# A change to a kernel

A Trainium2 kernel in Tile. Each change is traced through the code before it is run; then its result is given, and at the end why.

## The inputs

The reference program's inputs, by name, type and shape:

~~~text
L0_attn_hidden_states: float32 [4, 1024, 256]
L0_attn_queries: float32 [4, 64, 256]
L0_attn_combiners: float32 [4, 256, 64]
L0_ffn_W1: float32 [8, 256, 1024]
L0_ffn_b1: float32 [8, 1024]
L0_ffn_W2: float32 [8, 1024, 256]
L0_ffn_b2: float32 [8, 256]
L0_ffn_Wr: float32 [256, 8]
L0_ffn_br: float32 [8]
L0_c: float32 [4, 256]
L0_wmod: float32 [256, 1536]
L1_attn_w0: float32 [256, 1024]
L1_attn_w1: float32 [1024, 256]
L1_attn_w2: float32 [256, 1024]
L1_ffn_router_w: float32 [8, 256]
L1_ffn_expert_weights: float32 [8, 256, 256]
L1_c: float32 [4, 256]
L1_wmod: float32 [256, 1536]
~~~

## The kernel

This version passes the check below. Parts that the changes do not touch are left out, as marked.

~~~python
from contextlib import ExitStack
import concourse.bass as bass
import concourse.tile as tile
from concourse import mybir
from concourse.masks import make_identity
from concourse._compat import with_exitstack
F32 = mybir.dt.float32
F16 = mybir.dt.float16
I32 = mybir.dt.int32
AF = mybir.ActivationFunctionType
ALU = mybir.AluOpType
AX = mybir.AxisListType
EngineType = mybir.EngineType
ORDERED = {EngineType.PE, EngineType.Activation, EngineType.DVE, EngineType.Pool}
PSUM = bass.MemoryType.PSUM
DRAM = bass.MemoryType.DRAM
P = 128
B, S, D = 4, 1024, 256
NC = S // P
KD = D // P
E = 8
H = 1024
# ... lines 23 to 25 left out
NEVER = float(1 << 20)
LATE = 11
SPARE = 3
# ... lines 29 to 34 stand in the diff
    LATENCY, PATIENCE, GRACE = 0.12, 0.4, 0.3
    def __init__(self, rings=(), **room):
        self.room, self.rings, self.pieces = room, rings, []
    def slot(self, kind):
        return [kind, 0, False]
    def __call__(self, engine, us, do, after=(), holds=(), rank=0.0, at=0.0, lag=0.0):
        for slot in holds:
# ... lines 42 to 44 left out
    def run(self):
        room = dict(self.room)
        ring = {kind: [] for kind in self.rings}
        begun, ended, free, held = {}, {}, {}, []
        left = sorted(range(len(self.pieces)), key=lambda i: (self.pieces[i][5], i))
        t = 0.0
        while left:
            for entry in sorted(held):
                if entry[0] <= t:
# ... lines 54 to 56 left out
                    if not slot[1] and slot[0] in ring:
                        slots = ring[slot[0]]
# ... lines 59 to 98 left out
            if left:
# ... lines 100 to 108 left out
                assert later, "pieces wait for each other"
# ... lines 110 to 136 left out
):
    nc = tc.nc
    const = ctx.enter_context(tc.tile_pool(name="const", bufs=1))
    small = ctx.enter_context(tc.tile_pool(name="small", bufs=2))
    dram = ctx.enter_context(tc.tile_pool(name="dram", bufs=1, space=DRAM))
    poolW = tc.tile_pool(name="poolW", bufs=1, side="right")
    pw = poolW.__enter__()
    ps_1 = ctx.enter_context(tc.tile_pool(name="ps_1", bufs=3, space=PSUM))
    ps_2 = ctx.enter_context(tc.tile_pool(name="ps_2", bufs=2, space=PSUM))
    ps_m = ctx.enter_context(tc.tile_pool(name="ps_m", bufs=3, space=PSUM))
    def psum(pool, shape, name):
        tag = {id(ps_1): "p1", id(ps_2): "p2", id(ps_m): "pm"}[id(pool)]
        t = pool.tile([P, 512], F32, tag=tag, name=name)
        n = 1
        for s in shape[1:]:
            n *= s
        v = t[: shape[0], :n]
        if len(shape) == 3:
            v = v.rearrange("p (a b) -> p a b", b=shape[2])
        return v
# ... lines 157 to 186 left out
    for b in range(B):
# ... lines 188 to 193 left out
        if b == 1:
# ... lines 195 to 199 left out
                (rw_sb[:, :, :E], rwT),
            ):
# ... lines 202 to 208 stand in the diff
    nc.gpsimd.memset(ones, 1.0)
    rank = const.tile([P, E], F32, name="rank")
    for e in range(E):
        nc.gpsimd.memset(rank[:, e : e + 1], float(E - e))
    ones16 = const.tile([P, P], F16, name="ones16")
    nc.gpsimd.memset(ones16, 1.0)
    upto16 = const.tile([P, P], F16, name="upto16")
    past16 = const.tile([P, P], F16, name="past16")
    for dst, sign, op in ((upto16, 1, ALU.is_ge), (past16, -1, ALU.is_gt)):
        nc.gpsimd.affine_select(
# ... lines 219 to 222 left out
            base=0,
# ... lines 224 to 226 left out
    def iota(name, pattern, shape, base=0, mult=0, mask=None, pool=const):
        i = pa.tile(shape, I32, name=f"{name}_i", bufs=1)
        nc.gpsimd.iota(i, pattern=pattern, base=base, channel_multiplier=mult)
        if mask is not None:
            nc.vector.tensor_scalar(i, i, mask, None, ALU.bitwise_and)
        f = pool.tile(shape, F32, name=name, bufs=1)
# ... lines 233 to 238 stand in the diff
    expert_p = iota("expert_p", [[0, 1]], [P, 1], mult=1, mask=E - 1)
    same = iota("same", [[1, P]], [P, P], base=P, mult=-1, mask=E - 1, pool=pa)
    same16 = const.tile([P, P], F16, name="same16")
    nc.vector.tensor_scalar(same16, same, 0.0, None, ALU.is_equal)
    below16 = const.tile([P, P], F16, name="below16")
    nc.gpsimd.affine_select(
# ... lines 245 to 248 left out
        base=0,
# ... lines 250 to 257 left out
    def mod_rows(sT, w, at, n):
        pr = psum(ps_2, [B, n], "pm_mod")
# ... lines 260 to 269 left out
        shape = [src.shape[0], src.shape[1]]
# ... lines 271 to 283 left out
    def gather(dst, table, index, bound=None):
        return nc.gpsimd.indirect_dma_start(
            out=dst,
            out_offset=None,
            in_=table,
            in_offset=bass.IndirectOffsetOnAxis(ap=index, axis=0),
            bounds_check=bound,
            oob_is_err=False,
        )
    def plain(i):
        return getattr(i, "ins", i)
    class Pairs:
        def __init__(self, pool, scratch, name, n):
            def t(shape, dt, what, of=pool):
                return of.tile(shape, dt, name=f"{name}_{what}", bufs=1)
            self.n, self.J, self.name = n, blocks_of(n), name
            self.part = min(n, P // E)
            self.halves = n // self.part
            self.K = self.part * E
# ... lines 303 to 310 stand in the diff
            self.more = t([P, self.halves, P + 1], F16, "more")
            nc.vector.memset(self.more[:, :, P : P + 1], 1.0)
            self.limit = t([P, self.halves, self.J], F32, "limit")
            self.nth = t([P, self.J], F32, "nth")
            self.both = t([P, n + 1, E], F16, "both")
# ... lines 316 to 318 left out
        def route(self, scratch, logits, bias, at, k, step=1):
            cut = slice(at, at + (k - 1) * step + 1, step)
            one = self.one[:, :, cut, :]
            shape = [P, k, E]
            def t(tag):
                return scratch.tile(shape, F32, tag=f"r{k}_{tag}", name=f"r_{tag}", bufs=2)
# ... lines 325 to 330 left out
            for i in range(2):
                m = self.best[:, i, cut]
                nc.vector.tensor_reduce(m, left, AX.X, ALU.max)
                hit = t("hit")
                nc.vector.tensor_tensor(
                    hit, left, m.unsqueeze(2).to_broadcast(shape), ALU.is_equal
                )
# ... lines 338 to 344 stand in the diff
                )
                if i == 0:
                    rest = t("rest")
                    nc.vector.scalar_tensor_tensor(
                        rest, one[:, 0, :, :], -1e30, left, ALU.mult, ALU.add
                    )
                    left = rest
            both = self.both[:, at + 1 : at + (k - 1) * step + 2 : step, :]
            nc.vector.tensor_tensor(both, one[:, 0, :, :], one[:, 1, :, :], ALU.add)
        def turn(self, pool, h):
            at = h * self.part
            mine = self.both[:, at + 1 : at + self.part + 1, :]
# ... lines 357 to 370 left out
        def bases(self, pool):
            K = self.K
            pt = psum(pool, [K, self.halves], "pm_bases")
            for h in range(self.halves):
                for q in range(h + 1):
                    nc.tensor.matmul(
                        pt[:, h : h + 1],
                        lhsT=(below16 if q == h else same16)[:K, :K],
                        rhs=self.pairs[:K, q, :1],
                        start=(q == 0),
                        stop=(q == h),
                    )
# ... lines 383 to 417 stand in the diff
                nc.tensor.matmul(
                    self.pt,
                    lhsT=self.pairs[: self.K, h, :],
                    rhs=same16[: self.K, :E],
# ... lines 422 to 424 left out
        def staged(self, pool, scratch):
            def t(shape, what):
                return pool.tile(shape, F32, name=f"{self.name}_{what}", bufs=1)
# ... lines 428 to 432 left out
            R = 2 * E
# ... lines 434 to 439 left out
            self.which = scratch.tile([P, R], F32, name="g_which", bufs=1)
# ... lines 441 to 462 left out
            def t(shape, what, dt=F32):
                return scratch.tile(shape, dt, tag=f"g_{what}", name=f"g_{what}", bufs=1)
# ... lines 465 to 520 left out
            def t(shape, what, dt=F32):
                return scratch.tile(shape, dt, tag=f"g_{what}", name=f"g_{what}", bufs=1)
# ... lines 523 to 551 left out
            def t(what):
                return scratch.tile([P, J], F32, tag=f"g_{what}", name=f"g_{what}", bufs=1)
# ... lines 554 to 570 left out
        def list_weights(self, scratch):
            J, pb = self.J, self.pb
            def t(shape, what, dt=F32):
                return scratch.tile(shape, dt, tag=f"g_{what}", name=f"g_{what}", bufs=1)
# ... lines 575 to 578 left out
            nc.vector.tensor_scalar(
                wrow, expert[:, 2:], float(P), lane, ALU.mult, ALU.add
            )
            same = t([P, J], "same")
            nc.vector.tensor_tensor(same, expert[:, 2:], expert[:, :J], ALU.is_equal)
# ... lines 584 to 592 stand in the diff
                [P, self.halves, P], F16, tag="g_reached", name="g_reached", bufs=3
            )
            for h in range(self.halves):
                nc.vector.tensor_scalar(
                    reached[: self.K, h, :],
# ... lines 598 to 614 left out
        def find(self, scratch, pc, j):
# ... lines 616 to 626 left out
            nc.vector.scalar_tensor_tensor(
                self.row[:, j : j + 1], pc[:, P : P + 1], float(P), hits, ALU.mult, ALU.add
# ... lines 629 to 636 stand in the diff
            nc.vector.tensor_tensor(d, self.best[:, 0, :], self.best[:, 1, :], ALU.subtract)
# ... lines 638 to 693 stand in the diff
    gds, mds = [
# ... lines 695 to 697 left out
    for t in (*gds, *mds):
# ... lines 699 to 707 stand in the diff
    plan = Plan(p1=3, p2=2, pm=3, xn1=5, h1T=2, xn2=6, h2T=2, t1=1)
    PE, ACT, DVE, POOL = "PE", "ACT", "DVE", "POOL"
    tiles = {}
    def busy(us, cols=4 * P):
        pb = psum(ps_1, [P, 4 * P], "pm_busy")
# ... lines 713 to 716 left out
    def kept_busy(us, after, rank, at=0.0):
        ps = plan.slot("p1")
        return plan(PE, us, lambda: busy(us), after=after, holds=[ps], rank=rank, at=at)
    def mods_by_feature(which, column, at):
        ps = plan.slot("p1")
# ... lines 722 to 745 left out
        ps = plan.slot("p2")
        def mm():
            tiles["gate", i] = mod_rows(sT0, wm0, column * D, D)
# ... lines 749 to 752 left out
            lambda: gate_of(gate_rows[:, i, :], tiles["gate", i], pa),
# ... lines 754 to 757 left out
    def normalised(b, cs, key, slot, after, rank, at=0.0):
# ... lines 759 to 840 left out
                pb = tiles["pb", key, i] = psum(ps_m, [P, 2, D], "pm_b")
# ... lines 842 to 858 left out
    FIRSTS, SECONDS, SPLIT = [0.0, 1.27, 2.12, 2.24], [1.14, 3.78, 2.27, 3.07], 3
    def first_half(b, arrival):
        rank = FIRSTS[b]
        held = plan.slot("h1T")
        hT = buffer(("h1T", b), "h1T", [P, KD, NC, P])
        whole, slots = [], []
# ... lines 865 to 884 left out
        ps, gd, md = plan.slot("p1"), gds[b % 2], mds[b % 2]
# ... lines 886 to 913 left out
        before = [of_batch[b - 2]["t1"]] if b >= 2 else []
        d = plan(DVE, 0.6, diagonal, after=[*m, *before], holds=[ps], rank=rank - 0.3)
        ps, t1s = plan.slot("p1"), plan.slot("t1")
# ... lines 917 to 931 left out
        ps = plan.slot("p1")
# ... lines 933 to 951 left out
        before = of_batch[b - 2]["out"] if b >= 2 else []
# ... lines 953 to 961 left out
    def second_half(b):
        rank = SECONDS[b]
        hT, held, md = of_batch[b]["hT"], of_batch[b]["h1T"], mds[b % 2]
        outs, sums = [], {}
# ... lines 966 to 988 left out
        routed = [range(2)] if b != SPLIT else [range(1), range(1, 2)]
# ... lines 990 to 1019 left out
        for gs in routed:
# ... lines 1021 to 1024 left out
            d = plan(
                DVE,
                0.24 * 14 + 0.16 * 4 if k == NC else 0.22 * 14,
                route,
                after=[ready[g][0] for g in gs],
                holds=[ready[gs[-1]][1]],
                rank=rank - 0.2,
# ... lines 1032 to 1043 stand in the diff
                    )
                plan("SP", 4.0, store, after=back, holds=[slot], rank=rank)
    ps = plan.slot("p1")
    plan(PE, 6.5, lambda: busy(5.0), holds=[ps], at=0.5, rank=-5.0)
# ... lines 1048 to 1066 left out
        ps = plan.slot("p1")
# ... lines 1068 to 1081 left out
        ps = plan.slot("p2")
# ... lines 1083 to 1097 left out
        plan(ACT, 0.8, out_, after=[m], holds=[ps], rank=20.0)
    ps = plan.slot("p1")
# ... lines 1100 to 1110 left out
        after=[m2],
        holds=[ps2],
        rank=-0.9,
    )
    ps = plan.slot("p1")
# ... lines 1116 to 1119 left out
    for j in range(AHEAD):
        ps = plan.slot("p1")
# ... lines 1122 to 1127 left out
        first = -1.0 + 0.1 * j
        r = plan(DVE, 0.5, reach, after=[d], rank=first)
        m = plan(PE, 0.25, look, after=[r], holds=[ps], rank=first)
        plan(DVE, 0.6, find, after=[m], holds=[ps], rank=first)
# ... lines 1132 to 1135 left out
    l1 = ctx.enter_context(tc.tile_pool(name="l1", bufs=1))
# ... lines 1137 to 1140 left out
    SHA, SCA, GA, SHB, SCB, GB = range(6)
    mods1 = [l1.tile([P, B, D], F32, name=f"mod{i}") for i in range(6)]
    groups = [Pairs(l1, l1, "ga", 4 * B), Pairs(l1, l1, "gb", 3 * B)]
    mod_rows1 = dram.tile([B, 6, D], F32, name="mod_rows1")
# ... lines 1145 to 1154 stand in the diff
        pm=3,
        yg1=3,
# ... lines 1157 to 1161 left out
        hf=10,
        xg=4,
        xT=3,
        y=3,
        reached=3,
        diff=2,
        step=2,
        ln=3,
        rx=2,
        hid=2,
    )
    RINGS = tuple(room1)
    SP = "SP"
    made = {}
    home = {"yg1": early, "h1": early, "hT1": early, "tiny": early}
    def buf(kind, shape):
        return (home[kind] if kind in home else late).tile(
            shape, F32, tag=kind, name=kind, bufs=room1[kind]
# ... lines 1180 to 1201 stand in the diff
                    nc.scalar.mul(t, t, g.w[:, 0, s : s + 1])
                else:
                    nc.scalar.activation(
                        t, t, AF.Identity, bias=bias[:, s : s + 1], scale=g.w[:, 0, s : s + 1]
                    )
            def second(b=b, s=s):
                t = made[key, c, b]
                nc.vector.scalar_tensor_tensor(
                    t[:, 0, :], t[:, 1, :], g.w[:, 1, s : s + 1], t[:, 0, :], ALU.mult, ALU.add
                )
# ... lines 1212 to 1220 stand in the diff
        slot, slotT = plan.slot(f"h{kind}"), plan.slot(f"hT{kind}")
        sh, sc = mods
        lns = {part[0]: plan.slot("ln") for part in parts}
        last, hs = [], []
        for part in parts:
# ... lines 1226 to 1302 left out
        ts = []
# ... lines 1304 to 1347 left out
    def rectified(j, hid, p1, m4):
        for i in range(4):
            m = 4 * m4 + i
            nc.scalar.activation(
# ... lines 1352 to 1354 left out
                bias=w1buf[j % 2][:, KD * H + m : KD * H + m + 1],
            )
    def values(j, hid):
        w2 = w2buf[j % 2]
        p2 = psum(ps_2, [P, D], "p2_y")
        for m in range(KH):
            nc.tensor.matmul(
                p2,
                lhsT=hid[:, m, :],
                rhs=w2[:, m * D : (m + 1) * D],
                start=(m == 0),
                stop=(m == KH - 1),
            )
        return p2
    def biased(j, p2):
# ... lines 1370 to 1377 stand in the diff
    for k in range(KD):
        loads += [(a[:, k, :], w[k * P : (k + 1) * P, :]) for a, w in ((a0, fw0), (a2, fw2))]
    for k in range(2):
        cut = slice(4 * k, 4 * k + 4)
        loads.append((a1[:, cut, :], fw1.rearrange("(k p) d -> p k d", p=P)[:, cut, :]))
    loads += [(mods1[i], mod_rows1[:, i, :].partition_broadcast(P)) for i in range(6)]
    loads += [
        (
            ew[:, e : e + 2, :, :].rearrange("p e k o -> p e (k o)"),
            ew_in[e * P : (e + 2) * P, :].rearrange("(e p) f -> p e f", p=P),
        )
# ... lines 1389 to 1412 stand in the diff
            reached = g0.reach(work, j + AHEAD)
            new = new_hidden()
# ... lines 1415 to 1423 stand in the diff
    of_block = {}
    def late_block(j):
        key = ("b", j)
        last, two = of_block.get(j - 1, {}), of_block.get(j - 2, {})
        at = float(j - turning)
        if j > turning:
            w1 = [
                plan(
# ... lines 1432 to 1436 left out
                    lag=4.5,
# ... lines 1438 to 1441 left out
        w2 = plan(
# ... lines 1443 to 1447 left out
            lag=4.5 if j < passed - 2 else 0.0,
# ... lines 1449 to 1468 left out
        rows = []
        if j + 2 < passed:
            rows = [
                plan(
# ... lines 1473 to 1477 left out
                    lag=1.5,
                )
            ]
            of_block["rows", j + 2] = rows
        ps, xTs, hids = plan.slot("pm"), plan.slot("xT"), plan.slot("hid")
        def turn():
# ... lines 1484 to 1492 stand in the diff
        hs, rs = [d, *w1], []
# ... lines 1494 to 1503 left out
        of_block[j] = {"t": [t], "hids": hids, "rs": [*rs, w2]}
    def late_values(j, hids, after):
        key = ("b", j)
        at = float(j - turning)
        p2, ys = plan.slot("p2"), plan.slot("y")
# ... lines 1509 to 1524 stand in the diff
        tc.mark_branch_hint_location("late", "LikelyTaken", [EngineType.PE])
        tc.add_manual_dep(
            nc.cur_bb.bb.instructions[-1],
            before.name,
            mybir.DependencyInfo(mybir.DependencyClass.NoSync, mybir.DependencyReason.DATA),
# ... lines 1530 to 1542 left out
    o = of_block[passed - 1]
    late_values(passed - 1, o["hids"], o["rs"])
    firsts = {}
    for c in range(FIRST // B):
        sums = combine(
# ... lines 1548 to 1560 stand in the diff
        )
    with ExitStack() as ordered:
        ordered.enter_context(tc.manual_schedule(engines=ORDERED | {EngineType.SP}))
        filled = nc.values_load(g0.filled[:1, :1], min_val=0, max_val=g0.J)
        plan.run()
    with tc.If(filled > passed, preferred_fallthrough_block=True, label="late"):
        for j in range(passed, g0.J):
            g0.find(work, g0.look(ps_m, g0.reach(work, j)), j)
            g0.fetch(xgbuf[j % 4], h_rows, j)
        for j in range(passed, g0.J):
            weights_in(j)
            weights_out(j)
            xT = rows_turned(turn_rows(j))
# ... lines 1574 to 1580 stand in the diff
    plan = Plan(rings=RINGS, **room1)
    home["tiny"] = late
    decays = {0: ones[:, :1]}
    ew_flat = ew.rearrange("p e k o -> p (e k o)")
    def fast(c, slot, slotT, ts, before):
        key = ("f", c)
        hids = []
        for m in range(KH):
# ... lines 1589 to 1628 left out
            hids.append((d, hf))
# ... lines 1630 to 1636 stand in the diff
                    if half == 0:
                        made[key, "p2", b] = psum(ps_2, [P, D], "p2_f")
                    for m in range(4 * half, 4 * half + 4):
                        nc.tensor.matmul(
                            made[key, "p2", b],
# ... lines 1642 to 1694 left out
        ps = plan.slot("pm")
# ... lines 1696 to 1709 left out
    def routed(g, c, at, slotT, ts, rank):
        key = ("m", c)
        ps = plan.slot("pm")
        last = []
        for half in range(2):
            def mm(half=half):
                if half == 0:
                    made[key, "pl"] = psum(ps_m, [P, B, ROUTER], "pm_l")
                for b in (2 * half, 2 * half + 1):
                    for k in range(KD):
                        nc.tensor.matmul(
                            made[key, "pl"][:, b, :],
                            lhsT=made["n2", c, "hT"][:, k, b, :],
                            rhs=rw_sb[:, k, :],
                            start=(k == 0),
                            stop=(k == KD - 1),
                        )
            last = [
                plan(PE, 0.95, mm, after=[*ts, *last], holds=[ps, slotT], rank=rank)
            ]
        def route():
            g.route(late, made[key, "pl"][:, :, :E], None, at, B)
        def exponents():
            x = made[key, "x"] = tiny([P, B, E + 1], "rx")
            best = g.best[:, :, at : at + B]
            nc.vector.tensor_tensor(
                x[:, :, :E],
                made[key, "pl"][:, :, :E],
                best[:, 0, :].unsqueeze(2).to_broadcast([P, B, E]),
                ALU.subtract,
            )
            nc.vector.tensor_tensor(
                x[:, :, E : E + 1],
                best[:, 1, :].unsqueeze(2),
                best[:, 0, :].unsqueeze(2),
                ALU.subtract,
            )
        def tanh():
            nc.scalar.activation(made[key, "x"], made[key, "x"], AF.Tanh, scale=0.5)
        rx = plan.slot("rx")
        d = plan(DVE, 2.9, route, after=last, holds=[ps], rank=rank - 0.1)
        x = plan(DVE, 0.4, exponents, after=[d], holds=[ps, rx], rank=rank - 0.05)
        x = plan(ACT, 0.3, tanh, after=[x], holds=[rx], rank=rank)
        return d, (x, rx)
    def shares(g, c, at, vb, x, rank):
        key = ("m", c)
# ... lines 1756 to 1778 left out
        return plan(DVE, 2.2, do, after=[x[0]], holds=[x[1]], rank=rank)
    def moved(us, after, rank, holds=(), lag=1.2):
        return plan("DMA", us, lambda: None, after=after, holds=holds, rank=rank, lag=lag)
    def closed(g, after, rank):
        key = g.name
        ps = plan.slot("pm")
        def turn():
# ... lines 1786 to 1793 stand in the diff
        )
        ps = plan.slot("pm")
        m = plan(PE, 0.15, lambda: g.total(ps_m), after=[t], holds=[ps], rank=rank)
        d = plan(DVE, 2.3, lambda: g.close(late), after=[m], holds=[ps], rank=rank)
        ps = plan.slot("pm")
        m = plan(PE, 0.15, bases, after=[t], holds=[ps], rank=rank)
        b = plan(
            ACT, 0.2, lambda: g.based(made[key, "bases"]), after=[m], holds=[ps], rank=rank
        )
        ps = plan.slot("pm")
# ... lines 1804 to 1822 stand in the diff
            made[key, "reached"] = g.reach(late, j)
        def count_():
            made[key, "counts"] = g.look(ps_m, made[key, "reached"])
# ... lines 1826 to 1828 left out
        f = plan(
            DVE,
            0.6,
            lambda: g.find(late, made[key, "counts"], j),
            after=[m],
            holds=[look],
            rank=rank - 0.4,
# ... lines 1836 to 1842 stand in the diff
                g.wrow[:1, j : j + 1], min_val=0, max_val=(E - 1) * KD * D
            )
            pt = made[key, "pt"] = psum(ps_m, [P, KD, P], "pm_x")
            for k in range(KD):
                nc.tensor.transpose(
                    pt[:, k, :], made[key, "xg"][:, k * P : (k + 1) * P], ident
                )
        def turned_():
            made[key, "xT"] = buf("xT", [P, KD, P])
# ... lines 1852 to 1857 stand in the diff
        def mm():
            made[key, "p2"] = psum(ps_2, [P, D], "p2_e")
# ... lines 1860 to 1867 left out
        def out_():
# ... lines 1869 to 1878 stand in the diff
        g = last_pairs
# ... lines 1880 to 1893 left out
        for b in range(B):
            last, st = [], plan.slot("step")
            for j in range(E // 2):
# ... lines 1897 to 1930 left out
                last = [
                    plan(
                        DVE,
                        0.95,
# ... lines 1935 to 1941 stand in the diff
                sum_, xs = made[key, "sum", b], x_sb[:, c, b, :]
                nc.vector.tensor_tensor(sum_, sum_, mods1[GB][:, b, :], ALU.mult)
                nc.vector.tensor_tensor(xs, xs, sum_, ALU.add)
            def store(b=b):
                nc.sync.dma_start(out[b, c * P : (c + 1) * P, :], x_sb[:, c, b, :])
            f = plan(DVE, 0.9, done, after=last, holds=[st], rank=rank + 0.1 * b)
# ... lines 1948 to 1960 stand in the diff
            plan("BEFORE", 0.0, lambda: None, holds=[slot, slotT], rank=-9.0)
        else:
            sums = combine(
# ... lines 1964 to 1970 stand in the diff
                gb0,
# ... lines 1972 to 1975 left out
            slot, slotT, hs, ts = normal(
                ("n1", c), c, "1", [[d] for d in sums], (SHA, SCA), c - 1.2, [range(B)]
            )
# ... lines 1979 to 2013 stand in the diff
                    base + span * j / g.J,
                )
                for j in range(g.J)
            ]
            for q in range(first, c + 1):
                done = combine(
# ... lines 2020 to 2032 stand in the diff
                        out[:, q * P : (q + 1) * P, :].rearrange("b p d -> p b d"),
                        x_sb[:, q, :, :],
                    )
                plan(SP, 0.1, store, after=done, rank=(6.4, 8.2)[which] + 0.2 * (q - first))
    with tc.manual_schedule(engines=ORDERED | {EngineType.SP}):
        plan.run()
def kernel(**inputs):
# ... lines 2040 to 2045 left out
    def rows(a):
# ... lines 2047 to 2076 left out
    given, args = {}, []
# ... lines 2078 to 2087 left out
~~~

## The check

Each version is built for the chip and then run in the instruction-level simulator with its race detector on. The run must end, and the outputs must be finite and agree with the reference within bounds. A version can fail by a data race, a semaphore race, a deadlock, NaN or inf, wrong values, a read of memory that it has not written, or a refusal by the build. The simulator fills memory that was never written with NaN and refuses most reads of bytes that still belong to an earlier tile. Tile gives a tile its slot at its first write; tiles of one tag take their slots in the order in which the code first writes them, while other ready work may be reordered; a deadlock over slots is found when the kernel is built. The race detector takes semaphore waits and drains, with what follows from them, as order. Queue order serves between TensorE's matmuls and transposes, except in the row-tile case below; on another engine it does not order a compute instruction's write after an earlier compute instruction's read, whatever the distance. It also counts as data races, when nothing orders them, two engines on one PSUM bank and 32-partition quadrant, reads included; two matmuls from different row tiles of one tiling mode into one bank and quadrant; and two Pool instructions in which different Q7 cores both read or both write the same 16 partitions, the cores being counted from each operand's start partition. A wait on an engine's compute instruction covers its earlier compute instructions. Most reads of SBUF or PSUM bytes last written under another tensor's name are refused, padding included.

## Change 1, to the kernel above

~~~diff
--- before.py
+++ after.py
@@ -29,6 +29,7 @@
 FIRST = 8
 ROUTER = 64
 AHEAD = 3
+DX = D + 2
 W1ROW = KD * H + KH
 W2ROW = KH * D + D
 class Plan:
@@ -202,7 +203,7 @@
                 nc.sync.dma_start(dst, src)
     w1buf = [pw.tile([P, W1ROW], F32, name=f"w1_{i}") for i in range(2)]
     w2buf = [pw.tile([P, W2ROW], F32, name=f"w2_{i}") for i in range(2)]
-    xgbuf = [pw.tile([P, D], F32, name=f"xg_{i}") for i in range(4)]
+    xgbuf = [pw.tile([P, DX], F32, name=f"xg_{i}") for i in range(4)]
     ident = const.tile([P, P], F32, name="ident")
     make_identity(nc, ident)
     ones = const.tile([P, P], F32, name="ones")
@@ -233,6 +234,7 @@
         nc.gpsimd.tensor_copy(f, i)
         return f
     lane = iota("lane", [[0, 1]], [P, 1], mult=1)
+    twice = iota("twice", [[2 * P, NC * B]], [P, NC * B], mult=2)
     count = iota("count", [[1, P]], [P, P])
     count16 = const.tile([P, P], F16, name="count16")
     nc.gpsimd.tensor_copy(count16, count)
@@ -303,8 +305,11 @@
             self.one = t([P, 2, n, E], F16, "one")
             self.best = t([P, 2, n], F32, "best")
             self.w = t([P, 2, n], F32, "w")
-            self.pos = t([P, 2, n], F32, "pos")
-            self.slot = t([P, 2, n], I32, "slot")
+            self.meta = t([P, n, 2], F32, "meta")
+            nc.vector.tensor_copy(self.meta[:, :, 1], twice[:, :n])
+            self.beyond = t([P, 2], F32, "beyond")
+            nc.vector.memset(self.beyond, float(2 * n * P))
+            self.code = t([P, self.J], F32, "code")
             self.row = t([P, self.J], I32, "row")
             self.wrow = t([P, self.J], I32, "wrow")
             self.start = t([P, E], F32, "start")
@@ -338,7 +343,12 @@
                 nc.vector.tensor_tensor(
                     hit, hit, rank.unsqueeze(1).to_broadcast(shape), ALU.mult
                 )
-                first = scratch.tile([P, k], F32, tag=f"r{k}_first", name="r_first", bufs=2)
+                if i == 0:
+                    first = self.meta[:, cut, 0]
+                else:
+                    first = scratch.tile(
+                        [P, k], F32, tag=f"r{k}_first", name="r_first", bufs=2
+                    )
                 nc.vector.tensor_reduce(first, hit, AX.X, ALU.max)
                 nc.vector.tensor_tensor(
                     one[:, i, :, :], hit, first.unsqueeze(2).to_broadcast(shape), ALU.is_equal
@@ -383,35 +393,6 @@
             return pt
         def based(self, pt):
             nc.scalar.copy(self.base[: self.K], pt)
-        def ranks(self, pool):
-            K, part = self.K, self.part
-            pr = psum(pool, [P, self.n, E], "pm_rank")
-            for h in range(self.halves):
-                cut = slice(h * part, (h + 1) * part)
-                nc.tensor.matmul(
-                    pr[:, cut, :],
-                    lhsT=upto16,
-                    rhs=self.both[:, h * part + 1 : (h + 1) * part + 1, :],
-                    start=True,
-                    stop=False,
-                )
-                for q in range(h + 1):
-                    nc.tensor.matmul(
-                        pr[:, cut, :],
-                        lhsT=self.pairs[:K, q, :],
-                        rhs=(below16 if q == h else same16)[:K, :K],
-                        start=False,
-                        stop=(q == h),
-                    )
-            return pr
-        def places(self, scratch, pr):
-            n = self.n
-            r = scratch.tile([P, 2 * n, E], F32, tag="g_mine", name="r_r", bufs=1)
-            r = r.rearrange("p (i k) e -> p i k e", i=2)
-            nc.vector.tensor_tensor(
-                r, self.one, pr.unsqueeze(1).to_broadcast([P, 2, n, E]), ALU.mult
-            )
-            nc.vector.tensor_reduce(self.pos, r, AX.X, ALU.add)
         def total(self, pool):
             self.pt = psum(pool, [P, E], "pm_total")
             for h in range(self.halves):
@@ -584,9 +565,15 @@
             nc.vector.scalar_tensor_tensor(
                 self.wrow, same, NEVER, wrow, ALU.mult, ALU.add
             )
+            nc.vector.tensor_scalar(
+                self.code, self.pb[:, 0, :], -1.0, float(E), ALU.mult, ALU.add
+            )
         def list_experts(self):
             nc.vector.tensor_scalar(
                 self.wrow, self.pb[:, 0, :], float(KD * D), None, ALU.mult
+            )
+            nc.vector.tensor_scalar(
+                self.code, self.pb[:, 0, :], -1.0, float(E), ALU.mult, ALU.add
             )
         def reach(self, scratch, j):
             reached = scratch.tile(
@@ -629,8 +616,30 @@
             )
         def fetch(self, dst, rows, j):
             gather(dst, rows, self.row[:, j : j + 1])
+        def aim(self, scratch, xg, j):
+            dest = scratch.tile([P, 1], I32, tag="g_dest", name="g_dest", bufs=6)
+            nc.vector.scalar_tensor_tensor(
+                dest,
+                xg[:, D : D + 1],
+                self.code[:, j : j + 1],
+                xg[:, D + 1 : D + 2],
+                ALU.not_equal,
+                ALU.add,
+            )
+            return dest
+        def put(self, table, dest, y):
+            return plain(
+                nc.gpsimd.indirect_dma_start(
+                    out=table,
+                    out_offset=bass.IndirectOffsetOnAxis(ap=dest, axis=0),
+                    in_=y,
+                    in_offset=None,
+                    bounds_check=2 * self.n * P - 1,
+                    oob_is_err=False,
+                )
+            )
         def weights(self, scratch):
-            n, up1, origin = self.n, self.up1, self.origin
+            n = self.n
             def t(shape, what, dt=F32):
                 return scratch.tile(shape, dt, tag=f"g_{what}", name=f"g_{what}", bufs=1)
             d = t([P, n], "d")
@@ -638,56 +647,24 @@
             nc.scalar.activation(d, d, AF.Tanh, scale=0.5)
             for i, sign in ((0, 0.5), (1, -0.5)):
                 nc.vector.tensor_scalar(self.w[:, i, :], d, sign, 0.5, ALU.mult, ALU.add)
-            start = t([P, E], "start1")
-            nc.vector.memset(start[:, E - 1 :], 0.0)
-            nc.vector.tensor_copy(start[:, : E - 1], origin[:, 1:E])
-            own = t([P, E], "own_n")
-            nc.vector.tensor_tensor(own, up1[:, 1:], up1[:, :E], ALU.subtract)
-            jump = t([P, E], "jump")
-            nc.vector.tensor_tensor(jump, origin[:, E:], start, ALU.subtract)
-            one = self.one.rearrange("p i n e -> p (i n) e")
-            of = []
-            for what, by in (("at", start), ("own", own), ("jump", jump)):
-                yield
-                mine = t([P, 2 * n, E], "mine")
-                nc.vector.tensor_tensor(
-                    mine, one, by.unsqueeze(1).to_broadcast([P, 2 * n, E]), ALU.mult
-                )
-                yield
-                r = t([P, 2 * n], f"of_{what}")
-                nc.vector.tensor_reduce(r, mine, AX.X, ALU.add)
-                of.append(r)
-            yield
-            at, own, jump = of
-            pos = self.pos.rearrange("p i n -> p (i n)")
-            nc.vector.scalar_tensor_tensor(own, own, float(P), pos, ALU.mult, ALU.is_lt)
-            nc.vector.tensor_tensor(own, own, jump, ALU.mult)
-            nc.vector.tensor_tensor(at, at, own, ALU.add)
-            nc.vector.tensor_scalar(at, at, float(P), -1.0, ALU.mult, ALU.add)
-            nc.vector.tensor_tensor(
-                self.slot.rearrange("p i n -> p (i n)"), at, pos, ALU.add
-            )
-        def slots(self, scratch):
-            n = self.n
-            def t(shape, what, dt=F32):
-                return scratch.tile(shape, dt, tag=f"g_{what}", name=f"g_{what}", bufs=1)
-            move = t([P, E], "move")
-            nc.vector.tensor_scalar(move, self.start, float(P), -1.0, ALU.mult, ALU.add)
-            mine = t([P, 2 * n, E], "mine")
-            nc.vector.tensor_tensor(
-                mine,
-                self.one.rearrange("p i n e -> p (i n) e"),
-                move.unsqueeze(1).to_broadcast([P, 2 * n, E]),
-                ALU.mult,
-            )
-            slot = t([P, 2 * n], "slotf")
-            nc.vector.tensor_reduce(slot, mine, AX.X, ALU.add)
-            nc.vector.tensor_tensor(
-                self.slot.rearrange("p i n -> p (i n)"),
-                slot,
-                self.pos.rearrange("p i n -> p (i n)"),
-                ALU.add,
-            )
+    puts = {}
+    def put(name, *args):
+        ins = groups_of[name].put(values_of[name], *args)
+        for others in (name, f"{name} read"):
+            tc.declare_no_dep(ins, group=others, reason="other places")
+        tc.add_to_no_dep_group(name, ins)
+        puts.setdefault(name, []).append(ins.name)
+    def behind(ins, names):
+        for n in names:
+            tc.add_manual_dep(
+                ins,
+                n,
+                mybir.DependencyInfo(
+                    mybir.DependencyClass.Sync, mybir.DependencyReason.DATA
+                ),
+                reason="every pair has its values",
+            )
+    groups_of, values_of = {}, {}
     modT = const.tile([P, 4, B, KD], F32, name="modT")
     gates0 = dram.tile([B, 2, D], F32, name="gates0")
     SA, CA, SB, CB = range(4)
@@ -699,9 +676,10 @@
         nc.gpsimd.memset(t, 0.0)
     g0 = Pairs(const, pa, "g0", NC * B)
     g0.staged(const, pa)
-    h_rows = dram.tile([B * S + 1, D], F32, name="h_rows")
+    h_rows = dram.tile([B * S + 1, DX], F32, name="h_rows")
     for k in range(KD):
         nc.sync.dma_start(h_rows[B * S :, k * P : (k + 1) * P], ones[:1, :])
+    nc.sync.dma_start(h_rows[B * S :, D:], g0.beyond[:1, :])
     sT0 = silu_of(0, c0)
     sT1 = silu_of(1, c1)
     gate_rows = pa.tile([B, 2, D], F32, name="gate_rows", bufs=1)
@@ -1032,12 +1010,21 @@
             )
             for g in gs:
                 of_batch["route", b, g] = d
+            def mark(k=k, at=at):
+                first = at - at % B
+                nc.sync.dma_start(
+                    h_rows[first * P : (first + k * B) * P, D:].rearrange(
+                        "(c b p) d -> b p c d", b=B, p=P
+                    )[at % B],
+                    g0.meta[:, at : at + (k - 1) * B + 1 : B, :],
+                )
+            plan("SP", 1.0, mark, after=[d], rank=rank)
             for g in gs:
                 back, slot, key = backs[g]
                 def store(g=g, key=key):
                     at = 4 * g * B * P
                     nc.sync.dma_start(
-                        h_rows[at : at + 4 * B * P, :].rearrange(
+                        h_rows[at : at + 4 * B * P, :D].rearrange(
                             "(c b p) d -> b p c d", b=B, p=P
                         )[b],
                         tiles["xn", key],
@@ -1145,10 +1132,8 @@
     early = ctx.enter_context(tc.tile_pool(name="early", bufs=1))
     poolF = tc.tile_pool(name="poolF", bufs=2, side="right")
     work = poolF.__enter__()
-    y0 = dram.tile([g0.J * P, D], F32, name="y0")
-    for j in range(g0.J - SPARE, g0.J):
-        for k in range(KD):
-            nc.sync.dma_start(y0[j * P : (j + 1) * P, k * P : (k + 1) * P], ones)
+    y0 = dram.tile([2 * B * S, D], F32, name="y0")
+    groups_of["g0"], values_of["g0"] = g0, y0
     room1 = dict(
         p1=3,
         p2=2,
@@ -1180,22 +1165,22 @@
         )
     def tiny(shape, tag, n=2, dt=F32):
         return home["tiny"].tile(shape, dt, tag=tag, name=tag, bufs=n)
-    def combine(key, c, kind, y, g, tile_of, bias, gate, after, rank, at=0.0):
+    def combine(key, c, kind, g, tile_of, bias, gate, after, rank, at=0.0, stage=None):
         done = []
         for b in range(B):
             s = tile_of(b)
             slot = plan.slot(kind)
-            got = []
-            for i in range(2):
-                def fetch(b=b, s=s, i=i):
-                    if i == 0:
-                        made[key, c, b] = buf(kind, [P, 2, D])
-                    gather(made[key, c, b][:, i, :], y, g.slot[:, i, s : s + 1])
-                got.append(
-                    plan(
-                        POOL, 1.28, fetch, after=after, holds=[slot], rank=rank, at=at, lag=1.5
-                    )
-                )
+            def fetch(b=b, s=s):
+                t = made[key, c, b] = buf(kind, [P, 2, D])
+                y = values_of[g.name][2 * s * P : 2 * (s + 1) * P, :]
+                ins = plain(nc.sync.dma_start(t, y.rearrange("(p i) d -> p i d", i=2)))
+                if stage is not None:
+                    tc.declare_no_dep(ins, group=g.name, reason="other places")
+                    tc.add_to_no_dep_group(f"{g.name} read", ins)
+                behind(ins, puts[g.name][:stage])
+            got = plan(
+                SP, 0.1, fetch, after=after, holds=[slot], rank=rank, at=at, lag=2.7
+            )
             def first(b=b, s=s):
                 t = made[key, c, b][:, 0, :]
                 if bias is None:
@@ -1212,9 +1197,9 @@
                 nc.vector.tensor_tensor(t[:, 0, :], t[:, 0, :], gate[:, b, :], ALU.mult)
                 xs = x_sb[:, c, b, :]
                 nc.vector.tensor_tensor(xs, xs, t[:, 0, :], ALU.add)
-            a = plan(ACT, 0.45, first, after=[got[0]], holds=[slot], rank=rank)
+            a = plan(ACT, 0.6, first, after=[got], holds=[slot], rank=rank)
             done.append(
-                plan(DVE, 1.35, second, after=[got[1], a], holds=[slot], rank=rank + 0.01 * b)
+                plan(DVE, 1.35, second, after=[a], holds=[slot], rank=rank + 0.01 * b)
             )
         return done
     def normal(key, c, kind, after, mods, rank, parts):
@@ -1370,8 +1355,11 @@
         y = work.tile([P, D], F32, tag="y", name="y", bufs=3)
         nc.vector.tensor_tensor(y, p2, w2buf[j % 2][:, KH * D :], ALU.add)
         return y
-    def kept(j, y):
-        return plain(nc.sync.dma_start(y0[j * P : (j + 1) * P, :], y))
+    dests, ys0 = {}, {}
+    def aimed(j):
+        dests[j] = g0.aim(work, xgbuf[j % 4], j)
+    def kept(j):
+        put("g0", dests[j], ys0[j])
     def new_hidden():
         return work.tile([P, KH, P], F32, tag="hid", name="hid")
     loads = []
@@ -1389,24 +1377,24 @@
         for e in range(0, E, 2)
     ]
     turning, passed = g0.J - LATE, g0.J - SPARE
-    steps = g0.weights(work)
     def once(j):
-        if j == 3:
-            g0.places(work, g0.ranks(ps_m))
         if j in (4, 5):
             gate_of(rows1[:, 3 * j - 10, :], rows1[:, 3 * j - 10, :], work)
         if j == 5:
             nc.sync.dma_start(mod_rows1, rows1)
-        if j >= 6:
-            next(steps, None)
+        if j == 6:
+            g0.weights(work)
         if 8 <= j < 8 + len(loads):
             nc.sync.dma_start(*loads[j - 8])
     with tc.manual_schedule(engines=ORDERED | {EngineType.SP}):
         for j in range(2):
             g0.fetch(xgbuf[j], h_rows, j)
         xT, hid = rows_turned(turn_rows(0)), None
+        aimed(0)
         for j in range(turning):
             weights_in(j + 1)
+            if j > 1:
+                kept(j - 2)
             if j:
                 weights_out(j)
             g0.fetch(xgbuf[(j + 2) % 4], h_rows, j + 2)
@@ -1415,9 +1403,10 @@
             for m4 in range(2):
                 rectified(j, new, hidden(j, xT, m4), m4)
             xT = rows_turned(turn_rows(j + 1))
+            aimed(j + 1)
             g0.find(work, g0.look(ps_m, reached), j + AHEAD)
             if j:
-                kept(j - 1, biased(j - 1, values(j - 1, hid)))
+                ys0[j - 1] = biased(j - 1, values(j - 1, hid))
             hid = new
             once(j)
     plan = Plan(rings=RINGS, **room1)
@@ -1484,9 +1473,10 @@
             made[key, "pt"] = turn_rows(j)
         def turned_():
             made[key, "xT"] = rows_turned(made[key, "pt"])
+            aimed(j)
         if j > turning:
             t = plan(PE, 0.27, turn, after=of_block.get(("rows", j), []), holds=[ps], rank=at - 0.6)
-            d = plan(DVE, 0.45, turned_, after=[t], holds=[ps, xTs], rank=at - 0.6)
+            d = plan(DVE, 0.6, turned_, after=[t], holds=[ps, xTs], rank=at - 0.6)
         else:
             made[key, "xT"] = xT
             t = d = plan("BEFORE", 0.0, lambda: None, holds=[xTs], rank=-9.0)
@@ -1509,16 +1499,19 @@
         def mm():
             made[key, "p2"] = values(j, made[key, "hid"])
         def out_():
-            made[key, "y"] = biased(j, made[key, "p2"])
+            ys0[j] = biased(j, made[key, "p2"])
         if j == passed - 1:
             plan(PE, 0.05, expected, after=after, rank=at + 1.4)
         v = plan(PE, 3.55, mm, after=after, holds=[p2, hids], rank=at + 1.5)
         d = plan(DVE, 0.45, out_, after=[v], holds=[p2, ys], rank=at)
         of_block["kept", j] = plan(
-            SP, 0.1, lambda: kept(j, made[key, "y"]), after=[d], holds=[ys], rank=at, lag=2.2
+            POOL, 1.0, lambda: kept(j), after=[d], holds=[ys], rank=at, lag=2.2
         )
         return [d]
     made[("b", turning - 1), "hid"] = hid
+    of_block["kept", turning - 2] = plan(
+        POOL, 1.0, lambda: kept(turning - 2), at=0.4, rank=-2.0, lag=2.2
+    )
     def expected():
         ordered.close()
         before = [i for i in nc.cur_bb.bb.instructions if i.engine == EngineType.PE][-1]
@@ -1548,13 +1541,13 @@
             "c1",
             c,
             "yg1",
-            y0[: turning * P, :],
             g0,
             lambda b, c=c: c * B + b,
             None,
             gb0,
-            [of_block["kept", turning - 1]],
+            [of_block["kept", turning - 2], of_block["kept", turning - 1]],
             50.0 + c,
+            stage=turning,
         )
         firsts[c] = normal(
             ("n1", c), c, "1", [[d] for d in sums], (SHA, SCA), 50.0 + c, [range(B)]
@@ -1574,7 +1567,8 @@
             hid = new_hidden()
             for m4 in range(2):
                 rectified(j, hid, hidden(j, xT, m4), m4)
-            kept(j, biased(j, values(j, hid)))
+            aimed(j)
+            g0.put(y0, dests[j], biased(j, values(j, hid)))
     poolF.__exit__(None, None, None)
     poolW.__exit__(None, None, None)
     late = ctx.enter_context(tc.tile_pool(name="late", bufs=1, side="right"))
@@ -1630,7 +1624,7 @@
         sums, squares = [], []
         for b in range(B):
             ps = plan.slot("p2")
-            rank = c + 0.37 + 0.1 * b
+            rank = c + 0.5 + 0.1 * b
             last = []
             for half in range(2):
                 def mm(b=b, half=half):
@@ -1786,8 +1780,6 @@
             made[key, "turn"] = g.turn(ps_m, 0)
         def bases():
             made[key, "bases"] = g.bases(ps_m)
-        def ranks():
-            made[key, "ranks"] = g.ranks(ps_m)
         m = plan(PE, 0.3, turn, after=after, holds=[ps], rank=rank)
         t = plan(
             ACT, 0.7, lambda: g.turned(made[key, "turn"], 0), after=[m], holds=[ps], rank=rank
@@ -1804,19 +1796,8 @@
         m = plan(PE, 0.4, lambda: g.across(ps_m), after=[d], holds=[ps], rank=rank)
         e = plan(DVE, 0.2, g.list_experts, after=[m], holds=[ps], rank=rank)
         d = plan(DVE, 1.1, lambda: g.limits(late), after=[e, b], holds=[ps], rank=rank)
-        ps = plan.slot("pm")
-        m = plan(PE, 0.3, ranks, after=[t], holds=[ps], rank=rank + 0.3)
-        s = plan(
-            DVE,
-            0.8,
-            lambda: g.places(late, made[key, "ranks"]),
-            after=[m],
-            holds=[ps],
-            rank=rank + 0.3,
-        )
-        s = plan(DVE, 0.8, lambda: g.slots(late), after=[d, s], rank=rank + 0.5)
-        return d, e, s
-    def block(g, j, rows, y, lists, experts, stored, rank):
+        return d, e
+    def block(g, j, rows, lists, experts, stored, rank):
         key = (g.name, j)
         look = plan.slot("pm")
         def reach():
@@ -1836,7 +1817,7 @@
         )
         xg, ps, xTs = plan.slot("xg"), plan.slot("pm"), plan.slot("xT")
         def fetch():
-            made[key, "xg"] = buf("xg", [P, D])
+            made[key, "xg"] = buf("xg", [P, DX])
             g.fetch(made[key, "xg"], rows, j)
         def turn():
             made[key, "at"] = nc.tensor.value_load(
@@ -1852,6 +1833,9 @@
             nc.scalar.copy(made[key, "xT"], made[key, "pt"])
         f = plan(POOL, 1.28, fetch, after=[f, *stored], holds=[xg], rank=rank - 0.3)
         f = moved(0.5, [f], rank - 0.35, [xg], 1.0)
+        def aim():
+            made[key, "dest"] = g.aim(late, made[key, "xg"], j)
+        aimed = plan(DVE, 0.16, aim, after=[f, experts], holds=[xg], rank=rank - 0.2)
         m = plan(PE, 0.28, turn, after=[f, experts], holds=[xg, ps], rank=rank - 0.2)
         a = plan(ACT, 0.45, turned_, after=[m], holds=[ps, xTs], rank=rank - 0.2)
         p2, ys = plan.slot("p2"), plan.slot("y")
@@ -1869,10 +1853,10 @@
             made[key, "y"] = buf("y", [P, D])
             nc.scalar.copy(made[key, "y"], made[key, "p2"])
         def store():
-            nc.sync.dma_start(y[j * P : (j + 1) * P, :], made[key, "y"])
+            put(g.name, made[key, "dest"], made[key, "y"])
         m = plan(PE, 0.87, mm, after=[a], holds=[xTs, p2], rank=rank)
         a = plan(ACT, 0.45, out_, after=[m], holds=[p2, ys], rank=rank - 0.2)
-        s = plan(SP, 0.35, store, after=[a], holds=[ys], rank=rank - 0.2)
+        s = plan(POOL, 1.0, store, after=[a, aimed], holds=[ys], rank=rank - 0.2)
         return moved(0.5, [s], rank - 0.4, [ys], 1.6)
     def dense(c, slotT, ts, d, x, rank):
         key = ("d", c)
@@ -1935,7 +1919,7 @@
                         out_,
                         after=[m, x, *last],
                         holds=[ps, st],
-                        rank=rank + 0.1 * b + 0.02 * j - 0.5,
+                        rank=rank + 0.1 * b + 0.02 * j - 0.3,
                     )
                 ]
             def done(b=b):
@@ -1948,13 +1932,16 @@
             plan(SP, 0.1, store, after=[f], rank=rank)
     last_pairs = Pairs(l1, l1, "gc", B)
     lasts = {"decay": [], 0: [], 1: []}
-    y_of = [dram.tile([g.J * P, D], F32, name=f"{g.name}_y") for g in groups]
-    rows_of = [dram.tile([g.n * P + 1, D], F32, name=f"{g.name}_rows") for g in groups]
+    for g in groups:
+        groups_of[g.name] = g
+        values_of[g.name] = dram.tile([2 * g.n * P, D], F32, name=f"{g.name}_y")
+    rows_of = [dram.tile([g.n * P + 1, DX], F32, name=f"{g.name}_rows") for g in groups]
     vbs = [l1.tile([P, g.n], F32, name=f"{g.name}_vb") for g in groups]
     stored = {0: [], 1: []}
     for g, rows in zip(groups, rows_of):
         for k in range(KD):
             nc.sync.dma_start(rows[g.n * P :, k * P : (k + 1) * P], ones[:1, :])
+        nc.sync.dma_start(rows[g.n * P :, D:], g.beyond[:1, :])
     for c in range(NC):
         if c in firsts:
             slot, slotT, ts = plan.slot("h1"), plan.slot("hT1"), []
@@ -1964,7 +1951,6 @@
                 "c1",
                 c,
                 "yg1",
-                y0,
                 g0,
                 lambda b, c=c: c * B + b,
                 None,
@@ -1979,35 +1965,40 @@
         sums, decay = fast(c, slot, slotT, ts, lasts["decay"])
         lasts["decay"] = decay
         slot, slotT, hs, ts = normal(
-            ("n2", c), c, "2", [[d] for d in sums], (SHB, SCB), 7.65 if c == NC - 1 else c + 0.92, [range(B)]
+            ("n2", c), c, "2", [[d] for d in sums], (SHB, SCB), c + 1.1, [range(B)]
         )
         which = 0 if c < 4 else 1
         if c == NC - 1:
-            d, x = routed(last_pairs, c, 0, slotT, ts, 7.46)
-            dense(c, slotT, ts, d, x, 8.23)
+            d, x = routed(last_pairs, c, 0, slotT, ts, c + 1.1)
+            dense(c, slotT, ts, d, x, c + 1.2)
             continue
         g, first = groups[which], 4 * which
         at = (c - first) * B
-        d, x = routed(g, c, at, slotT, ts, c + 1.05)
+        d, x = routed(g, c, at, slotT, ts, c + 1.1)
         shares(g, c, at, vbs[which], x, c + 1.5)
         lasts[which].append(d)
         def store(c=c, at=at, which=which):
             nc.sync.dma_start(
-                rows_of[which][at * P : (at + B) * P, :].rearrange("(b p) d -> p b d", p=P),
+                rows_of[which][at * P : (at + B) * P, :D].rearrange("(b p) d -> p b d", p=P),
                 made["n2", c, "h"],
+            )
+        def mark(at=at, which=which, g=g):
+            nc.sync.dma_start(
+                rows_of[which][at * P : (at + B) * P, D:].rearrange("(b p) d -> p b d", p=P),
+                g.meta[:, at : at + B, :],
             )
         stored[which].append(
             plan(SP, 0.1, store, after=hs, holds=[slot], rank=c + 1.1, lag=3.5)
         )
+        stored[which].append(plan(SP, 0.1, mark, after=[d], rank=c + 1.1, lag=2.5))
         if c in (3, 6):
-            lists, experts, slots = closed(g, lasts[which], c + 0.97)
-            base, span = ([4.57, 1.5], [7.35, 0.66])[which]
+            lists, experts = closed(g, lasts[which], c + 0.9)
+            base, span = ((4.0, 2.2), (7.0, 0.9))[which]
             ys = [
                 block(
                     g,
                     j,
                     rows_of[which],
-                    y_of[which],
                     lists,
                     experts,
                     stored[which],
@@ -2020,13 +2011,12 @@
                     "c2",
                     q,
                     "yg2",
-                    y_of[which],
                     g,
                     lambda b, q=q, first=first: (q - first) * B + b,
                     vbs[which],
                     mods1[GB],
-                    [*ys, slots],
-                    (6.49, 7.89)[which] + 0.2 * (q - first),
+                    ys,
+                    (6.3, 8.2)[which] + 0.2 * (q - first),
                 )
                 def store(q=q):
                     nc.sync.dma_start(
~~~

### Trace

1. The hunks in order.
- `DX = D + 2`; `xgbuf` becomes [P, 258].
- `twice` is a new const [P, 32].
- `Pairs` gains `meta`, `beyond` and `code`, and loses `pos` and `slot`.
- `route` writes its i = 0 maximum into `meta[:, cut, 0]`.
- `ranks`, `places` and `slots` go.
- `list_weights` and `list_experts` write `code`.
- `aim` (tag `g_dest`, bufs 6), `put`, a second `put` outside `Pairs` and `behind` are added, and `weights` is shortened.
- `h_rows` becomes 258 wide, with `mark` DMAs and a `beyond` row.
- `y0` becomes [2*B*S, D], one row per pair.
- `combine` does one SP load instead of two gathers.
- `kept` scatters from Pool and is issued one iteration later.
- `block` gains `aim` and `put`; the group tables are reshaped; ranks move.

2. Destination index. `iota("twice", [[2 * P, NC * B]], [P, NC * B], mult=2)` gives 256*s + 2*p. At s=0, p=0 it is 0; at s=17, p=5 it is 4362; at s=31, p=127 it is 8190. All are exact in fp32. The helper's Pool copy into `f` writes `twice` before any `Pairs` reads it. `combine` reads rows `2*s*P : 2*(s+1)*P` as `(p i) d -> p i d`, so partition p, choice i is row 256*s + 2*p + i. The two agree.

3. Which choice? `rank` holds E - e, so for i = 0 `first` is E - e0, now in `meta[..., 0]`. `code` is -pb + E = E - e of the block. `ALU.not_equal` gives 0 when the block's expert is the first choice and 1 otherwise, and column D+1 is added. For token 5 of s=17 the result is 4362 or 4363. `list_experts` uses `pb[:, 0, :]` as the expert number in `float(KD * D)`, which fits. The printed lines do not show how g0's `expert[:, 2:]` is derived from `pb`, but `pb[:, 0, :]` is the same field.

4. Does a padded list entry corrupt a real row? The spare table row is `B * S`, and its last two columns come from `g0.beyond` = 2*32*128 = 8192. `aim` gives 8193, while `bounds_check` is 8191 with `oob_is_err=False`, so the write is dropped. For ga, n=16 gives 4096 against 4095; for gb, 3072 against 3071. Both close.

5. Who writes columns D and D+1 before the first gather? `mark` slices rows `first * P` to `(first + k * B) * P`, rearranged to [p, c, d] for one b, and reads `meta[:, at : at+(k-1)*B+1 : B, :]`, shape [P, k, 2]. For k=8, at=2, first=0 it takes s=2,6,...,30, matching the row order c, b, p. It comes after `d`, the route. `store` now covers `:D`. The whole row is written, and the gather of `h_rows` is a tracked read of all of it. In the group tables `stored` holds both pieces, and `block` waits on `*stored`.

6. Operands of `aim`: two fp32 SBUF columns of one tile plus a pointer scalar, all starting at partition 0, with an int32 output in SBUF. The Trainium skill's Vector page holds a hang only for two SBUF inputs starting in different quadrants; here they start in the same one. No PSUM is involved. `put` is an indirect scatter from Pool, which the DMA page gives as the engine for indirect transfers.

7. Repeated destinations? The DMA page warns that duplicated indices in one scatter keep only one writer. A token occurs once in one expert's list, and the two choices differ in the low bit. Real rows are therefore unique within one scatter and across scatters, and the declared freedom among puts concerns separate bytes.

8. Loop timing of `kept`, static part. Iteration j=0 fills `ys0` with nothing. At j=1, `ys0[0]` is made. At j=2, `kept(0)` scatters before `ys0[1]` is made. The last trip, turning-1, calls `kept(turning - 3)` and makes `ys0[turning - 2]`. A Pool piece then issues `kept(turning - 2)`, and `late_values` issues the next. No index is skipped. The `y` ring of 3 holds about two live tiles. `dests` live there are j-2 to j+1, four of six. `aimed(turning)` has run before `late_block(turning)`, which skips `turned_`.

9. Early load with `stage=turning`. It waits on pieces `kept` turning-2 and turning-1, so `puts["g0"][:turning]` is blocks 0 to turning-1, all called by then. `behind` adds Sync edges to each. The DMA page says only a completion semaphore orders such transfers, and these edges provide one. The removed code read `y0[: turning * P, :]` for the same token tiles, so those pairs live in those blocks. Later puts address other tokens. Later loads take `[:None]`, all puts, and are not excluded from ordinary tracking, so puts inside the `If` are covered too.

10. Unwritten value rows? The deleted `ones` fill of the spare blocks served rows by slot. Now every pair's row is written by the block containing it, either among the first `passed` or in the `If` when `filled > passed`. The load finds written bytes. In the `If`, `aimed(j)` reads `xgbuf[j % 4]`; three blocks use distinct buffers.

11. xg buffers. `aimed(j+1)` in iteration j reads buffer (j+1)%4, and the fetch of j+5 into it is later and tracked. In `block`, `aim` holds `xg`, so the plan keeps the slot until it ends.

12. Could `g_dest` with six slots lock? The plan has no slot for it. With xT=3 and xg=4, aim j+6 may be planned before mm j, which makes seven live destinations, and DVE then waits for put j. Put j needs PE mm j and ACT. A cycle also needs a PE piece before mm j that waits on DVE work after aim j+6. Fetch j+6 cannot start until turn j+2 ends and then costs about 1.28 + 0.5 + 1.0 us before the aim. Since mm j is ready early and costs 0.87, PE would have to be full of lower-rank work throughout. The omitted `fast` pieces prevent settling it, and no cycle can be written out from the printed lines. The risk stays open.

13. `weights` no longer contains `yield`, so `g0.weights(work)` at j=6 executes fully and writes `g.w` before any combine. `upto16` only loses its use in the removed `ranks`. The `combine` calls match the new parameter order. Space grows by 32 bytes in `xgbuf` and small tiles, and `pos` and `slot` are removed.

14. Weighing. Indices, padding, column writers and load ordering all close. The riskiest new access is the early load of `y0` beside running scatters, closed by `behind(ins, puts[g.name][:stage])`. The remaining danger is a possible slot cycle over `g_dest`, not a shown one. The forecast is a pass with moderate confidence.

Verdict before the run: it passes the check (chance of passing: 62 in 100).

### Result

The version deadlocked.

~~~text
DeadlockException: Deadlock detected!
Tile g_dest_9665 (needed by I-9666, InstTensorScalarPtr from kernel.py::621) is waiting for a slot of tag 'g_dest' (without tag= or offset=, a tile's tag is its name) of pool 'late' (bufs=6); all of that tag's slots are held by g_dest_9447, g_dest_9455, g_dest_9470, g_dest_9489, g_dest_9598, g_dest_9661.
If the tiles on a line above must be live at the same time, raise bufs= for their tag or give some of them another tag.
  line 2074, in kernel: with tile.TileContext(nc) as tc:
~~~

## Trying a fix

Step 12 found it: in pool `late` all six `g_dest` slots are held when I-9666 asks for `g_dest_9665`, because `aimed` reserves no plan slot. Count `g_dest` like `y`, from `aim` through the put, and take it before `turn`.

~~~diff
--- before.py
+++ after.py
@@ -1150,4 +1150,5 @@
         y=3,
         reached=3,
+        dest=6,
         diff=2,
         step=2,
@@ -1836,6 +1837,7 @@
         def aim():
             made[key, "dest"] = g.aim(late, made[key, "xg"], j)
-        aimed = plan(DVE, 0.16, aim, after=[f, experts], holds=[xg], rank=rank - 0.2)
-        m = plan(PE, 0.28, turn, after=[f, experts], holds=[xg, ps], rank=rank - 0.2)
+        ds = plan.slot("dest")
+        aimed = plan(DVE, 0.16, aim, after=[f, experts], holds=[xg, ds], rank=rank - 0.2)
+        m = plan(PE, 0.28, turn, after=[f, experts, aimed], holds=[xg, ps], rank=rank - 0.2)
         a = plan(ACT, 0.45, turned_, after=[m], holds=[ps, xTs], rank=rank - 0.2)
         p2, ys = plan.slot("p2"), plan.slot("y")
@@ -1857,6 +1859,6 @@
         m = plan(PE, 0.87, mm, after=[a], holds=[xTs, p2], rank=rank)
         a = plan(ACT, 0.45, out_, after=[m], holds=[p2, ys], rank=rank - 0.2)
-        s = plan(POOL, 1.0, store, after=[a, aimed], holds=[ys], rank=rank - 0.2)
-        return moved(0.5, [s], rank - 0.4, [ys], 1.6)
+        s = plan(POOL, 1.0, store, after=[a, aimed], holds=[ys, ds], rank=rank - 0.2)
+        return moved(0.5, [s], rank - 0.4, [ys, ds], 1.6)
     def dense(c, slotT, ts, d, x, rank):
         key = ("d", c)
~~~

A seventh `aim` is planned only after the oldest put and its transfer end, so that put is written first. With `turn` behind `aimed`, each block takes `xg`, `dest`, `xT`, `p2` and `y` in one order, and these cannot wait in a circle. No space is added. The reordered plan could expose another tag's deadlock, and the left-out scheduler lines are likely to treat `dest` as they treat `y`. A pass is favoured. Chance of passing: 77 in 100.

The patched version produced NaN or inf.

~~~text
NonfiniteError: y0_1783 has 65536 nan elements, 100%
~~~

### A second try, on top of the first

The `g_dest` deadlock is gone; a fault it hid now shows. In `y0_1783`, 65536 elements are NaN, which is 128 * 2 * 256, exactly one `fetch` load in `combine`, with no row written. Destinations and bounds recount correctly, so an early load running before its puts is likely. That load passes `stage=turning`, is declared free of group `g0` and joins `g0 read`, so its order rests on `behind` alone; the declarations likely cancel those edges. With `kept` moved to Pool, SP no longer waits there for block results. The repair here is to supply order from `y0` itself. Every put is exempt from the others in the same way, so a load tracked only to the last put would not cover earlier ones; both exemptions go, and the `ga` and `gb` tables are mended too.

~~~diff
--- before.py
+++ after.py
@@ -651,7 +651,4 @@
     def put(name, *args):
         ins = groups_of[name].put(values_of[name], *args)
-        for others in (name, f"{name} read"):
-            tc.declare_no_dep(ins, group=others, reason="other places")
-        tc.add_to_no_dep_group(name, ins)
         puts.setdefault(name, []).append(ins.name)
     def behind(ins, names):
@@ -1176,7 +1173,4 @@
                 y = values_of[g.name][2 * s * P : 2 * (s + 1) * P, :]
                 ins = plain(nc.sync.dma_start(t, y.rearrange("(p i) d -> p i d", i=2)))
-                if stage is not None:
-                    tc.declare_no_dep(ins, group=g.name, reason="other places")
-                    tc.add_to_no_dep_group(f"{g.name} read", ins)
                 behind(ins, puts[g.name][:stage])
             got = plan(
~~~

Tracked puts wait for one another, a load waits for every earlier put in the code, and later puts wait for the loads. All these edges point backwards in code order, so among themselves they close no circle, and no space is added. If the rows are missing because the scatters drop them or land elsewhere, the NaN stays; left-out lines prevent excluding that. The single-load count favours missing order, but only moderately. Chance of passing: 52 in 100.

The patched version passed the check.

The run bears out missing order: destinations and bounds are unchanged, yet the NaN is gone. The message does not name the load, so that it was an early one stays likely but unshown. That the declarations cancelled `behind`'s edges stays a guess, and neither removal ran alone, nor did the patched version run on a chip. "Every put is exempt" is false: the one in the `If` calls `g0.put(y0, ...)`. That the `ga` and `gb` tables are "mended too" is unsupported: no message shows a fault there, and their loads, planned without `stage`, carried no declaration. The patch cures both faults for the check but over-orders: scatters whose real rows differ now wait for one another. `late_block` still plans no `g_dest` slot.

## Why change 1 failed

Two rules decide the case. The first comes from the message and from Tile's slots: where `tc.manual_schedule` keeps a planner's order, and the last read of an old tile can wait for work behind the first write of the new one, a ring tile that several engines use needs a planned slot from first write to last read, or enough `bufs` for the tiles that the planned order keeps live at once. Before the change `block` had no `g_dest`: blocks were stored by `j`, with `ys` held. The message names tiles, not the rest of the cycle; likely a put waited, through Pool, PE or ACT, for a DVE instruction behind the stopped `aim`.

The second comes from the runs: accesses declared independent must not share bytes that one of them writes, unless they are ordered by something shown to hold. Puts among themselves qualify, since their real rows differ. An early load does not, because it reads rows that those puts write. Before the change the gathers from `y0` and the stores into it carried no declaration, so ordinary tracking ordered them. With that tracking back, the same destinations give written rows.

On a chip. The build stops while the instructions are being ordered, so no program exists and nothing reaches a chip.

The trace in hindsight. Step 12 had the right suspicion. It stated "The plan has no slot for it" and counted "seven live destinations", then left the matter open because no cycle could be written out; step 14 forecast a pass.

The code offered a stronger test. The ring tiles `xg`, `xT` and `y` in `block` are planned with the slots `xg`, `xTs` and `ys`; `g_dest` had none. Step 12 set the live tiles against xT=3 and xg=4, but `xT` is freed at the matmul, while `g_dest` stays live until `put`, through `y=3` as well. The lead can thus be three in `y`, three in `xT` and more in `xg`, above six without PE being far behind.

Step 12 was also wrong that "A cycle also needs a PE piece before mm j". The put keeps its place in the Pool order, and a later block's `fetch` planned before it waits for that block's `find` on DVE, which may stand behind the stopped `aim`. That circle needs no PE piece and can be written from the printed lines; whether it is the one that closed is not shown.

Step 9 went wrong with "these edges provide one", and steps 10 and 14 rested on it. It checked that `puts["g0"][:turning]` lists the right blocks, but not that the edges survive on a load declared free of that very group. The declaration covered pairs that do share bytes, and that was visible. The patched version keeps those edges and adds ordinary tracking.

To carry over. When a change adds a ring tile that several engines use to a kernel whose engine order is fixed by a planner, check that the planner holds a slot for it from its first write to its last read, with a count no larger than `bufs`. If it does not, sum the rings between those two points and compare with `bufs`. A sum above `bufs` is a deadlock only if the last read of an old tile waits for work behind the first write of the new one. When a change declares accesses independent, check that no pair so declared shares bytes that one of the two writes, unless some other order is shown to hold between them. Edges drawn by hand count as that order only once it is known that they survive the declaration.
